# A change to a kernel

A Trainium2 kernel in Tile. Each change is traced through the code before it is run; then its result is given, and at the end why.

## The inputs

From the reference program:

~~~python
kernel_name = 'mk_seq_preln_d1_jaxref_r8_549cf1'
_drawn_inputs = setup_inputs
def setup_inputs(seed: int=0):
    np.random.seed(seed)
    _w = jnp.asarray
    def _L0_attn_setup():
        import jax, jax.numpy as jnp
        import numpy as np
        EPS = 1e-05
        HEADS = 16
        DIM_HEAD = 64
        SCALE = DIM_HEAD ** (-0.5)
        def _layernorm(x, g, b):
            mu = jnp.mean(x, axis=-1, keepdims=True)
            var = jnp.var(x, axis=-1, keepdims=True)
            return (x - mu) * jax.lax.rsqrt(var + EPS) * g + b
        key = jax.random.key(seed)
        ks = jax.random.split(key, 4)
        b, n, dim = (2, 256, 128)
        inner = HEADS * DIM_HEAD
        x = jax.random.normal(ks[0], (b, n, dim), dtype=jnp.float32)
        Wq = jax.random.normal(ks[1], (dim, inner), dtype=jnp.float32) * dim ** (-0.5)
        Wkv = jax.random.normal(ks[2], (dim, 2 * DIM_HEAD), dtype=jnp.float32) * dim ** (-0.5)
        Wo = jax.random.normal(ks[3], (inner, dim), dtype=jnp.float32) * inner ** (-0.5)
        return {'x': x, 'ln1_g': jnp.ones((dim,), jnp.float32), 'ln1_b': jnp.zeros((dim,), jnp.float32), 'Wq': Wq, 'Wkv': Wkv, 'Wo': Wo, 'ln2_g': jnp.ones((dim,), jnp.float32), 'ln2_b': jnp.zeros((dim,), jnp.float32)}
    _L0_attn_in = _L0_attn_setup()
    def _L0_ffn_setup():
        import jax, jax.numpy as jnp
        import numpy as np
        H = 128
        F = 512
        E = 8
        TOP_K = 2
        B, S = (1, 256)
        key = jax.random.key(seed)
        k0, k1, k2, k3 = jax.random.split(key, 4)
        hidden_states = jax.random.normal(k0, (B, S, H), dtype=jnp.float32)
        gate_w = jax.random.normal(k1, (E, H), dtype=jnp.float32) * 0.02
        gate_up_w = jax.random.normal(k2, (E, 2 * F, H), dtype=jnp.float32) * 0.02
        down_w = jax.random.normal(k3, (E, H, F), dtype=jnp.float32) * 0.02
        return {'hidden_states': hidden_states, 'gate_w': gate_w, 'gate_up_w': gate_up_w, 'down_w': down_w}
    _L0_ffn_in = _L0_ffn_setup()
    _d = {'L0_attn_x': _L0_attn_in['x'], 'L0_attn_ln1_g': _L0_attn_in['ln1_g'], 'L0_attn_ln1_b': _L0_attn_in['ln1_b'], 'L0_attn_Wq': _L0_attn_in['Wq'], 'L0_attn_Wkv': _L0_attn_in['Wkv'], 'L0_attn_Wo': _L0_attn_in['Wo'], 'L0_attn_ln2_g': _L0_attn_in['ln2_g'], 'L0_attn_ln2_b': _L0_attn_in['ln2_b'], 'L0_ffn_gate_w': _L0_ffn_in['gate_w'], 'L0_ffn_gate_up_w': _L0_ffn_in['gate_up_w'], 'L0_ffn_down_w': _L0_ffn_in['down_w']}
    _x0 = _d['L0_attn_x']
    _d['L0_attn_x'] = jax.random.normal(jax.random.fold_in(jax.random.key(seed), 1), (4, 512, 128), dtype=_x0.dtype)
    del _x0
    return _d
def setup_inputs(seed=0):
    import zlib
    import numpy as np
    out = dict(_drawn_inputs(seed))
    spreads = {'L0_attn_ln1_g': (1.0, 0.2),
     'L0_attn_ln1_b': (0.0, 0.1),
     'L0_attn_ln2_g': (1.0, 0.2),
     'L0_attn_ln2_b': (0.0, 0.1)}
    factors = {'L0_ffn_gate_w': 8.0, 'L0_ffn_gate_up_w': 8.0, 'L0_ffn_down_w': 8.0}
    for name, (base, spread) in spreads.items():
        noise = np.random.default_rng([zlib.crc32(name.encode()), seed]).standard_normal(out[name].shape)
        drawn = base * np.exp(spread * noise) if base else spread * noise
        out[name] = jnp.asarray(drawn.astype(out[name].dtype))
    for name, factor in factors.items():
        out[name] = (out[name] * factor).astype(out[name].dtype)
    return out
~~~

## The kernel

This version passes the check below.

~~~python
import math
from contextlib import ExitStack
import concourse.bass as bass
import concourse.tile as tile
from concourse import mybir
from concourse.masks import make_identity
from concourse._compat import with_exitstack
F32 = mybir.dt.float32
I32 = mybir.dt.int32
U32 = mybir.dt.uint32
AF = mybir.ActivationFunctionType
ALU = mybir.AluOpType
AX = mybir.AxisListType
EPS = 1e-05
HEADS = 16
DH = 64
SCALE = DH ** (-0.5)
TURN = 5
PE, REST = True, False
TOP_K = 2
WIDE = 128
ROW = 144
NONE = 8192
@with_exitstack
def tile_attention_then_moe(
    ctx: ExitStack,
    tc: tile.TileContext,
    x: bass.AP,
    g1: bass.AP,
    b1: bass.AP,
    wq: bass.AP,
    wkv: bass.AP,
    wo: bass.AP,
    g2: bass.AP,
    b2: bass.AP,
    gate_t: bass.AP,
    gu_t: bass.AP,
    down_t: bass.AP,
    out: bass.AP,
):
    nc = tc.nc
    P = 128
    B, S, D = x.shape
    NT = S // P
    NP = HEADS // 2
    E, F2 = gu_t.shape[1:]
    F = F2 // 2
    NF = F // P
    const = ctx.enter_context(tc.tile_pool(name="const", bufs=1))
    p2 = ctx.enter_context(tc.tile_pool(name="p2", bufs=2))
    p1 = ctx.enter_context(tc.tile_pool(name="p1", bufs=1))
    once = ctx.enter_context(tc.tile_pool(name="once", bufs=1))
    p6 = ctx.enter_context(tc.tile_pool(name="p6", bufs=7))
    p4 = ctx.enter_context(tc.tile_pool(name="p4", bufs=4))
    p9 = ctx.enter_context(tc.tile_pool(name="p9", bufs=9))
    p11 = ctx.enter_context(tc.tile_pool(name="p11", bufs=11))
    p3 = ctx.enter_context(tc.tile_pool(name="p3", bufs=3))
    small = ctx.enter_context(tc.tile_pool(name="small", bufs=4))
    ps_sc = ctx.enter_context(tc.tile_pool(name="ps_sc", bufs=2, space=bass.MemoryType.PSUM))
    ps_tp = ctx.enter_context(tc.tile_pool(name="ps_tp", bufs=3, space=bass.MemoryType.PSUM))
    ps_av = ctx.enter_context(tc.tile_pool(name="ps_av", bufs=1, space=bass.MemoryType.PSUM))
    N = B * S
    FULL = [
        max(0, ((b + 1) * S * TOP_K - E * (WIDE - 1) + WIDE - 1) // WIDE) for b in range(B - 1)
    ]
    STARTS = [0] + FULL
    TILES = STARTS[-1] + (N * TOP_K - STARTS[-1] * WIDE + E * (WIDE - 1)) // WIDE
    STARTS.append(TILES)
    spare = E * N
    dram = ctx.enter_context(tc.tile_pool(name="dram", bufs=1, space=bass.MemoryType.DRAM))
    slots = dram.tile([E * N + 2 * P, ROW], F32, tag="slots", name="slots")
    parts = dram.tile([TOP_K * N, D], F32, tag="parts", name="parts")
    xs = []
    for b in range(B):
        xb = const.tile([P, NT, D], F32, tag=f"x{b}", name=f"x{b}")
        nc.sync.dma_start(xb, x[b].rearrange("(p c) d -> p c d", p=P))
        xs.append(xb)
    g1_sb = const.tile([P, 1], F32, tag="g1", name="g1_sb")
    b1_sb = const.tile([P, 1], F32, tag="b1", name="b1_sb")
    nc.scalar.dma_start(g1_sb, g1.rearrange("(p o) -> p o", o=1))
    nc.scalar.dma_start(b1_sb, b1.rearrange("(p o) -> p o", o=1))
    wkk = const.tile([P, 2, DH], F32, tag="wkk", name="wkk")
    wv = const.tile([P, DH], F32, tag="wv", name="wv")
    for j in range(2):
        nc.scalar.dma_start(wkk[:, j, :], wkv[:, 0:DH])
    nc.scalar.dma_start(wv, wkv[:, DH : 2 * DH])
    wq_sb = const.tile([P, NP, P], F32, tag="wq", name="wq_sb")
    nc.scalar.dma_start(wq_sb, wq.rearrange("d (c i) -> d c i", i=P))
    wo_sb = const.tile([P, NP, D], F32, tag="wo", name="wo_sb")
    nc.sync.dma_start(wo_sb, wo.rearrange("(c p) d -> p c d", p=P))
    g2_sb = const.tile([P, D], F32, tag="g2", name="g2_sb")
    b2_sb = const.tile([P, D], F32, tag="b2", name="b2_sb")
    nc.sync.dma_start(g2_sb, g2.partition_broadcast(P))
    nc.sync.dma_start(b2_sb, b2.partition_broadcast(P))
    gate_sb = const.tile([P, E], F32, tag="gate", name="gate_sb")
    nc.sync.dma_start(gate_sb, gate_t)
    ident = const.tile([P, P], F32, tag="ident", name="ident")
    make_identity(nc, ident)
    neg_half = const.tile([P, NT], F32, tag="neg_half", name="neg_half")
    nc.gpsimd.memset(neg_half, -0.5)
    euler = const.tile([P, NT], F32, tag="euler", name="euler")
    nc.gpsimd.memset(euler, math.e)
    rank = const.tile([P, NT, E], F32, tag="rank", name="rank")
    for e in range(E):
        nc.gpsimd.memset(rank[:, :, e : e + 1], float(E - e))
    below = const.tile([P, 2, P], F32, tag="below", name="below")
    nc.gpsimd.memset(below, 1.0)
    nc.gpsimd.affine_select(
        below[:, 0, :], below[:, 0, :], [[1, P]], ALU.is_gt, 0.0, base=0, channel_multiplier=-1
    )
    def numbers(what, shape, pattern, base=0, channel=0):
        t = const.tile(shape, F32, tag=what, name=what)
        nc.gpsimd.iota(
            t, pattern, base=base, channel_multiplier=channel, allow_small_or_imprecise_dtypes=True
        )
        return t
    token = numbers("token", [P, B, NT], [[TOP_K * S, B], [1, NT]], base=-NONE, channel=TOP_K * NT)
    first = numbers("first", [P, E], [[N, E]])
    expert = numbers("expert", [P, E], [[1, E]])
    tile_no = numbers("tile_no", [P, TILES], [[1, TILES]])
    tile_at = numbers("tile_at", [P, TILES], [[WIDE, TILES]], base=-spare)
    full = numbers("full", [P, N // WIDE + 1], [[WIDE, N // WIDE + 1]])
    upto = const.tile([P, E, E], F32, tag="upto", name="upto")
    nc.gpsimd.memset(upto, 1.0)
    nc.gpsimd.affine_select(
        upto, upto, [[1, E], [-1, E]], ALU.is_ge, 0.0, base=0, channel_multiplier=0
    )
    some = const.tile([P, NT + 1, E], F32, tag="some", name="some")
    nc.gpsimd.memset(some, 0.0)
    free = const.tile([P, E], F32, tag="free", name="free")
    nc.gpsimd.tensor_copy(free, first)
    taken = const.tile([P, E], F32, tag="taken", name="taken")
    nc.gpsimd.tensor_copy(taken, first)
    gap = const.tile([1, 1], F32, tag="gap", name="gap")
    PER = 10
    assert WIDE <= 2 * P and (E * N + 2 * P) % (PER * P) == 0
    blank = p2.tile([P, PER, ROW], F32, tag="exT", name="blank")
    nc.gpsimd.memset(blank, 0.0)
    for g in range(0, (E * N + 2 * P) // P, PER):
        nc.sync.dma_start(
            slots[g * P : (g + PER) * P, :].rearrange("(g p) d -> p g d", p=P), blank
        )
    def moments(src, tag, twice=False, st=None):
        n = src.shape[1]
        if st is None:
            st = small.tile([P, n, 6], F32, tag="st", name=f"st_{tag}")
            for c in range(n):
                nc.vector.bn_stats(st[:, c, :], src[:, c, :])
            yield
        mv = small.tile([P, n, 2], F32, tag="mv", name=f"mv_{tag}")
        for c in range(n):
            nc.vector.bn_aggr(mv[:, c, :], st[:, c, :])
        ve = small.tile([P, n], F32, tag="ve", name=f"ve_{tag}")
        if twice:
            nc.vector.tensor_scalar(ve, mv[:, :, 1], 1.0 + EPS, EPS * EPS, ALU.mult, ALU.add)
        else:
            nc.vector.tensor_scalar_add(ve, mv[:, :, 1], EPS)
        rstd = small.tile([P, n], F32, tag="rstd", name=f"rstd_{tag}")
        nc.gpsimd.tensor_tensor(rstd, ve, neg_half[:, 0:n], ALU.pow)
        return mv, rstd
    def normalize(dst, src, tag, twice=False):
        mv, rstd = yield from moments(src, tag, twice)
        n = src.shape[1]
        less = small.tile([P, n], F32, tag="less", name=f"less_{tag}")
        nc.gpsimd.tensor_tensor(less, mv[:, :, 0], rstd, ALU.mult)
        nc.gpsimd.tensor_scalar_mul(less, less, -1.0)
        yield
        for c in range(n):
            nc.scalar.activation(
                dst[:, c, :], src[:, c, :], AF.Identity, bias=less[:, c : c + 1],
                scale=rstd[:, c : c + 1],
            )
    def pause(n):
        for _ in range(n):
            yield
    def apart(others, scatter):
        for other in others + (read if others is filled else []):
            tc.declare_no_dep(scatter.ins, other.ins, reason="each token's rows are its own")
        others.append(scatter)
        nc.gpsimd.memset(gap, 0.0)
    def follow(ins, scatters):
        for scatter in scatters:
            tc.add_manual_dep(
                ins.ins, scatter.ins.name,
                mybir.DependencyInfo(mybir.DependencyClass.Sync, mybir.DependencyReason.DATA),
                reason="reads what was scattered",
            )
    def project(b):
        xn = p2.tile([P, NT, D], F32, tag="ln", name=f"xn_{b}")
        yield from normalize(xn, xs[b], f"a{b}", twice=True)
        yield PE
        tp = ps_tp.tile([P, NT, P], F32, tag="tp", name=f"tp_x_{b}")
        for c in range(NT):
            nc.tensor.transpose(tp[:, c, :], xn[:, c, :], ident)
        xnT = p1.tile([P, NT, P], F32, tag="xnT", name=f"xnT_{b}")
        nc.vector.tensor_scalar(xnT, tp, g1_sb, b1_sb, ALU.mult, ALU.add)
        xnT_flat = xnT.rearrange("p c t -> p (c t)")
        yield PE
        kp = ps_tp.tile([P, S], F32, tag="tp", name=f"kp_{b}")
        nc.tensor.matmul(kp, wkk.rearrange("p j d -> p (j d)"), xnT_flat, start=True, stop=True)
        kT = p2.tile([P, S], F32, tag="kT", name=f"kT_{b}")
        nc.vector.tensor_copy(kT, kp)
        v = p2.tile([P, NT, DH], F32, tag="v", name=f"v_{b}")
        qT = []
        if b > 0:
            yield PE
        for c in range(NP):
            qp = ps_tp.tile([P, S], F32, tag="tp", name=f"qp_{b}_{c}")
            nc.tensor.matmul(qp, wq_sb[:, c, :], xnT_flat, start=True, stop=True)
            qT.append(p9.tile([P, S], F32, tag="qT", name=f"qT_{b}_{c}"))
            nc.scalar.mul(qT[c], qp, SCALE)
            qkv[b] = qT, kT, v
            yield PE
            if c == 0:
                vp = ps_tp.tile([P, NT, DH], F32, tag="tp", name=f"vp_{b}")
                for t in range(NT):
                    nc.tensor.matmul(vp[:, t, :], xnT[:, t, :], wv, start=True, stop=True)
                nc.vector.tensor_copy(v, vp)
                yield PE
    def scores(b, p, t):
        qT, kT, _ = qkv[b]
        sc = ps_sc.tile([P, 2, S], F32, tag="sc", name=f"sc_{b}_{p}_{t}")
        for j in range(2):
            half = slice(j * DH, (j + 1) * DH)
            nc.tensor.matmul(
                sc[:, j, :], qT[p][half, t * P : (t + 1) * P], kT[half, :], start=True, stop=True
            )
        return sc
    def largest(b, p, t, sc):
        nmax = small.tile([P, 2], F32, tag="nmax", bufs=6, name=f"nmax_{b}_{p}_{t}")
        nc.vector.tensor_reduce(nmax, sc, AX.X, ALU.max, negate=True)
        return sc, nmax
    def weigh(b, p, t, sc, nmax):
        ex = p6.tile([P, 2, S], F32, tag="ex", name=f"ex_{b}_{p}_{t}")
        den = small.tile([P, 2], F32, tag="den", bufs=6, name=f"den_{b}_{p}_{t}")
        for j in range(2):
            nc.scalar.activation(
                ex[:, j, :], sc[:, j, :], AF.Exp, bias=nmax[:, j : j + 1],
                accum_out=den[:, j : j + 1],
            )
        return ex, den
    def divide(b, p, t, ex, den):
        rden = small.tile([P, 2], F32, tag="rden", bufs=6, name=f"rden_{b}_{p}_{t}")
        nc.vector.reciprocal(rden, den)
        nc.gpsimd.tensor_scalar_mul(ex[:, 0, :], ex[:, 0, :], rden[:, 0:1])
        nc.vector.tensor_scalar_mul(ex[:, 1, :], ex[:, 1, :], rden[:, 1:2])
    def turn(b, p, t, ex, exT):
        copies = []
        for j in range(2):
            tp = ps_tp.tile([P, NT, P], F32, tag="tp", name=f"tp_{b}_{p}_{t}_{j}")
            for c in range(NT):
                nc.tensor.transpose(tp[:, c, :], ex[:, j, c * P : (c + 1) * P], ident)
            copies.append((exT[:, j, :, t * P : (t + 1) * P], tp))
        return copies
    def values(b, p, exT, oT):
        v = qkv[b][2]
        av = ps_av.tile([P, S], F32, tag="av", name=f"av_{b}_{p}")
        for c in range(NT):
            for j in range(2):
                nc.tensor.matmul(
                    av[j * DH : (j + 1) * DH, :], v[:, c, :], exT[:, j, c, :],
                    start=(c == 0), stop=(c == NT - 1),
                )
            if c < NT - 1:
                yield
        oT[p] = p11.tile([P, S], F32, tag="oT", name=f"oT_{b}_{p}")
        nc.scalar.copy(oT[p], av)
        if p == NP - 1:
            others.append([output(b, oT), PE])
        yield
    def output(b, oT):
        late = b == B - 1
        y = p2.tile([P, NT, D], F32, tag="y", name=f"y_at_{b}")
        if late:
            st = small.tile([P, NT, 6], F32, tag="st", name=f"st_c{b}")
        nc.gpsimd.tensor_tensor(
            xs[b], xs[b], b2_sb.unsqueeze(1).to_broadcast([P, NT, D]), ALU.add
        )
        for t in range(NT):
            yp = ps_tp.tile([P, D], F32, tag="tp", name=f"yp_{b}_{t}")
            for c in range(NP):
                nc.tensor.matmul(
                    yp, oT[c][:, t * P : (t + 1) * P], wo_sb[:, c, :],
                    start=(c == 0), stop=(c == NP - 1),
                )
            nc.scalar.copy(y[:, t, :], yp)
            if late and t > 0:
                nc.vector.bn_stats(st[:, t - 1, :], y[:, t - 1, :])
            yield PE if t < NT - 1 else REST
        if late:
            nc.vector.bn_stats(st[:, NT - 1, :], y[:, NT - 1, :])
            yield from pause(1)
            yield from between_late(b, y, st)
        else:
            yield from between(b, y)
        yield from route(b, *hs.pop(b))
    def advance(queue, on_pe=None):
        for row in list(queue):
            while on_pe is None or row[1] == on_pe:
                try:
                    row[1] = next(row[0]) or REST
                except StopIteration:
                    queue.remove(row)
                    break
                return
    def attention():
        steps = [
            (b, p, t) for b in range(B) for p in range(NP) for t in range(NT)
        ]
        end = len(steps)
        held, exTs, oTs, rows, aheads = {}, {}, {}, [], []
        tiles = experts()
        aheads.append([project(0), REST])
        while 0 not in qkv:
            advance(aheads)
        def score(i):
            held[i] = largest(*steps[i], scores(*steps[i]))
        def softmax(i):
            held[i] = weigh(*steps[i], *held[i])
        def pieces(on_pe):
            advance(others, on_pe if i < end else None)
            advance(aheads, on_pe)
        for i in range(0, end + TURN, 2):
            if 0 < i <= end:
                divide(*steps[i - 1], *held[i - 1])
            if i % (NP * NT) == 10 and steps[i][0] + 1 < B:
                b = steps[i][0] + 1
                aheads.append([project(b), REST])
            if i < end:
                score(i)
                score(i + 1)
            else:
                next(tiles)
            pieces(True)
            if i < NP:
                advance(aheads, True)
            for s in (i - TURN, i - TURN + 1):
                copies = []
                if 0 <= s < end:
                    b, p, t = steps[s]
                    if t == 0:
                        exTs[b, p] = p2.tile([P, 2, NT, S], F32, tag="exT", name=f"exT_{b}_{p}")
                    copies = turn(b, p, t, held.pop(s)[0], exTs[b, p])
                    nc.scalar.copy(*copies[0])
                    if s == i - TURN:
                        nc.vector.tensor_copy(*copies[1])
                    if t == NT - 1:
                        oT = oTs.setdefault(b, [None] * NP)
                        rows.append([values(b, p, exTs.pop((b, p)), oT), REST])
                if i < end:
                    softmax(s + TURN)
                if s > i - TURN and copies:
                    nc.scalar.copy(*copies[1])
            pieces(False)
            if i >= end:
                next(tiles)
            advance(rows)
            advance(rows)
            if i < end:
                divide(*steps[i], *held[i])
            pieces(False)
            if i in (end - 4, end - 2):
                next(tiles)
        while rows:
            advance(rows)
        for _ in tiles:
            advance(others)
    def between(g, y):
        yn = p2.tile([P, NT, D], F32, tag="ln2", name=f"yn_{g}")
        yield from normalize(yn, y, f"c{g}")
        yield
        nc.gpsimd.tensor_tensor(yn, yn, g2_sb.unsqueeze(1).to_broadcast([P, NT, D]), ALU.mult)
        yield
        nc.gpsimd.tensor_tensor(xs[g], xs[g], yn, ALU.add)
        yield
        hn = p2.tile([P, NT, ROW], F32, tag="hn", name=f"hn_{g}")
        yield from normalize(hn[:, :, 0:D], xs[g], f"d{g}")
        yield PE
        hs[g] = hn, turned(g, hn)
        yield PE
    def between_late(g, y, st):
        mv, rstd = yield from moments(y, f"c{g}", st=st)
        yield
        xg = xs[g]
        yn = p2.tile([P, NT, D], F32, tag="ln2", name=f"yn_{g}")
        for c in range(NT):
            nc.vector.scalar_tensor_tensor(
                yn[:, c, :], y[:, c, :], mv[:, c, 0:1], g2_sb, ALU.subtract, ALU.mult
            )
        yield
        yield from pause(1)
        for c in range(NT):
            nc.vector.scalar_tensor_tensor(
                xg[:, c, :], yn[:, c, :], rstd[:, c : c + 1], xg[:, c, :], ALU.mult, ALU.add
            )
        yield
        hn = p2.tile([P, NT, ROW], F32, tag="hn", name=f"hn_{g}")
        mv, rstd = yield from moments(xg, f"d{g}")
        yield from pause(2)
        for c in range(NT):
            nc.vector.tensor_scalar(
                hn[:, c, 0:D], xg[:, c, :], mv[:, c, 0:1], rstd[:, c : c + 1],
                ALU.subtract, ALU.mult,
            )
        yield from pause(1)
        yield PE
        hs[g] = hn, turned(g, hn)
        yield from pause(1)
        yield PE
    def turned(g, hn):
        tp = ps_tp.tile([P, NT, P], F32, tag="tp", name=f"tp_h_{g}")
        for c in range(NT):
            nc.tensor.transpose(tp[:, c, :], hn[:, c, 0:D], ident)
        hT = p1.tile([P, NT, P], F32, tag="hT", name=f"hT_{g}")
        nc.vector.tensor_copy(hT, tp)
        return hT
    def route(g, hn, hT):
        n = NT
        late = g == B - 1
        def t1(what):
            return small.tile([P, n], F32, tag=what, name=f"{what}_{g}")
        def t8(what):
            return small.tile([P, n, E], F32, tag=what, name=f"{what}_{g}")
        def wide(a):
            return a.unsqueeze(2).to_broadcast([P, n, E])
        hits = small.tile([P, TOP_K, n, E], F32, tag="hits", bufs=2, name=f"hits_{g}")
        def first_largest(a, m, what, hit):
            eq, r = t8("eq_" + what), t1("r_" + what)
            nc.vector.tensor_tensor(eq, a, wide(m), ALU.is_equal)
            nc.vector.tensor_tensor(eq, eq, rank[:, 0:n, :], ALU.mult)
            nc.vector.tensor_reduce(r, eq, AX.X, ALU.max)
            nc.vector.tensor_tensor(hit, eq, wide(r), ALU.is_equal)
        lp = ps_tp.tile([P, n, E], F32, tag="tp", name=f"lp_{g}")
        for c in range(n):
            nc.tensor.matmul(lp[:, c, :], hT[:, c, :], gate_sb, start=True, stop=True)
        yield
        lmax, lg = t1("lmax"), t8("lg")
        nc.vector.tensor_reduce(lmax, lp, AX.X, ALU.max)
        nc.vector.tensor_tensor(lg, lp, wide(lmax), ALU.subtract)
        first_largest(lp, lmax, "a", hits[:, 0])
        yield
        rest, second = t8("rest"), t1("second")
        nc.vector.scalar_tensor_tensor(rest, hits[:, 0], -3e38, lg, ALU.mult, ALU.add)
        nc.vector.tensor_reduce(second, rest, AX.X, ALU.max)
        power = t1("power")
        nc.gpsimd.tensor_tensor(power, euler, second, ALU.pow)
        first_largest(rest, second, "b", hits[:, 1])
        yield
        top = t8("top")
        nc.vector.tensor_tensor(top, hits[:, 0], hits[:, 1], ALU.add)
        for c in range(n):
            nc.vector.tensor_tensor(some[:, c + 1], some[:, c], top[:, c], ALU.add)
        yield
        weight = small.tile([P, TOP_K, n], F32, tag="weight", name=f"weight_{g}")
        both = t1("both")
        nc.vector.tensor_scalar_add(both, power, 1.0)
        nc.vector.reciprocal(weight[:, 0], both)
        nc.vector.tensor_tensor(weight[:, 1], weight[:, 0], power, ALU.mult)
        won = small.tile([P, TOP_K, n, E], F32, tag="won", bufs=2, name=f"won_{g}")
        for k in range(TOP_K):
            nc.vector.tensor_tensor(won[:, k], hits[:, k], wide(weight[:, k]), ALU.mult)
        nc.vector.tensor_tensor(hn[:, :, D : D + E], won[:, 0], won[:, 1], ALU.add)
        row = t8("row")
        nc.vector.tensor_tensor(row, top, wide(token[:, g, :]), ALU.mult)
        nc.vector.scalar_tensor_tensor(
            hn[:, :, D + E :], hits[:, 1], float(NT), row, ALU.mult, ALU.add
        )
        if late:
            yield from pause(1)
        yield PE
        cp = ps_tp.tile([P, 2, E], F32, tag="tp", name=f"cp_{g}")
        for i in range(2):
            nc.tensor.matmul(cp[:, i], below[:, i, :], some[:, n], start=True, stop=True)
        yield
        base, at = small.tile([P, E], F32, tag="base", name=f"base_{g}"), t8("at")
        nc.vector.tensor_tensor(base, free, cp[:, 0], ALU.add)
        nc.vector.tensor_tensor(
            at, some[:, 0:n], base.unsqueeze(1).to_broadcast([P, n, E]), ALU.add
        )
        nc.vector.tensor_tensor(free, free, cp[:, 1], ALU.add)
        hit_at = small.tile([P, TOP_K, n, E], F32, tag="hit_at", bufs=2, name=f"hit_at_{g}")
        nc.vector.tensor_tensor(
            hit_at, hits, at.unsqueeze(1).to_broadcast([P, TOP_K, n, E]), ALU.mult
        )
        slot = small.tile([P, TOP_K, n], F32, tag="slot", bufs=2, name=f"slot_{g}")
        nc.vector.tensor_reduce(slot, hit_at, AX.X, ALU.add)
        index = small.tile([P, TOP_K, n], U32, tag="index", bufs=2, name=f"index_{g}")
        nc.vector.tensor_copy(index, slot)
        planning = plan(g)
        for c in range(n):
            for k in range(TOP_K):
                yield
                apart(filled, nc.gpsimd.indirect_dma_start(
                    slots, bass.IndirectOffsetOnAxis(ap=index[:, k, c : c + 1], axis=0),
                    hn[:, c, :], None,
                ))
                if c * TOP_K + k < 4:
                    next(planning, None)
        for _ in planning:
            pass
    def plan(g):
        T = STARTS[g + 1] - STARTS[g]
        if T == 0:
            return
        last = g == B - 1
        def t8(what, n):
            return once.tile([P, n, E], F32, tag=what, name=f"{what}_{g}")
        def t1(what):
            return once.tile([P, E], F32, tag=what, name=f"{what}_{g}")
        def over(a, n):
            return a.unsqueeze(1).to_broadcast([P, n, E])
        def across(a, n):
            return a.unsqueeze(2).to_broadcast([P, a.shape[1], n])
        count = t1("count")
        nc.vector.tensor_tensor(count, free, taken, ALU.subtract)
        most = N // WIDE
        more = once.tile([P, E, most], F32, tag="more", name=f"more_{g}")
        nc.vector.tensor_tensor(
            more, across(count, most),
            full[:, 0 if last else 1 :][:, 0:most].unsqueeze(1).to_broadcast([P, E, most]),
            ALU.is_gt if last else ALU.is_ge,
        )
        need = t1("need")
        nc.vector.tensor_reduce(need, more, AX.X, ALU.add)
        sums = t8("sums", E)
        nc.vector.tensor_tensor(sums, over(need, E), upto, ALU.mult)
        ends = t1("ends")
        nc.vector.tensor_reduce(ends, sums, AX.X, ALU.add)
        yield
        begins = t1("begins")
        nc.vector.tensor_tensor(begins, ends, need, ALU.subtract)
        mine = const.tile([P, T, E], F32, tag=f"mine{g}", name=f"mine_{g}")
        past = t8("past", T)
        no = tile_no[:, 0:T]
        nc.vector.tensor_tensor(mine, across(no, E), over(begins, T), ALU.is_ge)
        nc.vector.tensor_tensor(past, across(no, E), over(ends, T), ALU.is_ge)
        nc.vector.tensor_tensor(mine, mine, past, ALU.subtract)
        yield
        shift = t1("shift")
        nc.vector.scalar_tensor_tensor(shift, begins, -float(WIDE), taken, ALU.mult, ALU.add)
        which = once.tile([P, 2, T], F32, tag="which", name=f"which_{g}")
        nc.vector.tensor_tensor(past, mine, over(expert, T), ALU.mult)
        nc.vector.tensor_reduce(which[:, 0, :], past, AX.X, ALU.add)
        yield
        where = t8("where", T)
        nc.vector.tensor_tensor(where, across(tile_at[:, 0:T], E), over(shift, T), ALU.add)
        nc.vector.tensor_tensor(where, where, mine, ALU.mult)
        nc.vector.tensor_reduce(which[:, 1, :], where, AX.X, ALU.add)
        nc.vector.tensor_scalar_add(which[:, 1, :], which[:, 1, :], float(spare))
        table = const.tile([P, 2, T], I32, tag=f"table{g}", name=f"table_{g}")
        nc.vector.tensor_copy(table, which)
        if not last:
            tiles = t1("tiles")
            nc.vector.tensor_reduce(tiles, mine.rearrange("p t e -> p e t"), AX.X, ALU.add)
            nc.vector.scalar_tensor_tensor(taken, tiles, float(WIDE), taken, ALU.mult, ALU.add)
        yield
        for t in range(T):
            plans[STARTS[g] + t] = (
                mine[:, t : t + 1, :], table[0:1, 0, t : t + 1], table[0:1, 1, t : t + 1],
                list(filled),
            )
    def experts():
        NCH = WIDE // P
        GF = S // WIDE
        def value(at, most):
            return nc.values_load(
                at, engines=[mybir.EngineType.SP], min_val=0, max_val=most,
                skip_runtime_bounds_check_because="plan() bounds it: a tile is of an expert or spare",
            )
        got = {}
        def load(t):
            while t not in plans:
                assert others
                advance(others)
            mine, e_at, slot_at, scatters = plans[t]
            e = value(e_at, E - 1)
            at = value(slot_at, spare)
            gu = p4.tile([P, F2], F32, tag="gu", name=f"gu_{t}")
            dn = p4.tile([P, NF, D], F32, tag="down", name=f"down_{t}")
            xt = p4.tile([P, NCH, ROW], F32, tag="xt", name=f"xt_{t}")
            rows = nc.sync.dma_start(
                xt, slots[bass.ds(at, WIDE), :].rearrange("(c p) d -> p c d", p=P)
            )
            follow(rows, scatters)
            for scatter in filled[len(scatters) :]:
                tc.declare_no_dep(rows.ins, scatter.ins, reason="to slots that no tile has yet")
            read.append(rows)
            nc.sync.dma_start(gu, gu_t[:, bass.ds(e, 1), :].rearrange("p o f -> p (o f)"))
            nc.sync.dma_start(dn, down_t[:, bass.ds(e, 1)].rearrange("p o f d -> p (o f) d"))
            got[t] = xt, gu, dn
        def prepare(t):
            xt, gu, dn = got[t]
            tp = ps_tp.tile([P, NCH, P], F32, tag="tp", name=f"tp_e_{t}")
            for c in range(NCH):
                nc.tensor.transpose(tp[:, c, :], xt[:, c, 0:D], ident)
            xT = p2.tile([P, NCH * P], F32, tag="xeT", name=f"xeT_{t}")
            nc.scalar.copy(xT, tp.rearrange("p c t -> p (c t)"))
            of = small.tile([P, NCH, 2, E], F32, tag="of", name=f"of_{t}")
            nc.vector.tensor_tensor(
                of, xt[:, :, D:].rearrange("p c (i e) -> p c i e", i=2),
                plans[t][0].unsqueeze(1).to_broadcast([P, NCH, 2, E]), ALU.mult,
            )
            w = small.tile([P, NCH, 2], F32, tag="w", name=f"w_{t}")
            nc.vector.tensor_reduce(w, of, AX.X, ALU.add)
            row = small.tile([P, NCH], U32, tag="row", name=f"row_{t}")
            nc.vector.tensor_scalar_add(row, w[:, :, 1], float(NONE))
            act = p2.tile([P, NF, WIDE], F32, tag="act", name=f"act_{t}")
            got[t] = xT, gu, dn, w, row, act
        def up(t, f0):
            xT, gu, act = got[t][0], got[t][1], got[t][5]
            ps = ps_sc.tile([P, 2, GF, WIDE], F32, tag="sc", name=f"gu_{t}_{f0}")
            for g in range(GF):
                for j in range(2):
                    at = j * F + (f0 + g) * P
                    nc.tensor.matmul(
                        ps[:, j, g, :], gu[:, at : at + P], xT, start=True, stop=True
                    )
            yield
            ge = p3.tile([P, GF, WIDE], F32, tag="ge", name=f"ge_{t}_{f0}")
            nc.scalar.activation(ge, ps[:, 0], AF.Gelu)
            nc.vector.tensor_tensor(act[:, f0 : f0 + GF, :], ge, ps[:, 1], ALU.mult)
        def down(t):
            _, _, dn, w, row, act = got.pop(t)
            ps = ps_tp.tile([P, NCH, D], F32, tag="tp", name=f"dn_{t}")
            for c in range(NCH):
                for f in range(NF):
                    nc.tensor.matmul(
                        ps[:, c, :], act[:, f, c * P : (c + 1) * P], dn[:, f, :],
                        start=(f == 0), stop=(f == NF - 1),
                    )
            y = p3.tile([P, NCH, D], F32, tag="ye", name=f"ye_{t}")
            nc.vector.tensor_tensor(
                y, ps, w[:, :, 0:1].to_broadcast([P, NCH, D]), ALU.mult
            )
            for c in range(NCH):
                apart(added, nc.gpsimd.indirect_dma_start(
                    parts, bass.IndirectOffsetOnAxis(ap=row[:, c : c + 1], axis=0),
                    y[:, c, :], None, bounds_check=TOP_K * N - 1, oob_is_err=False,
                ))
        def ahead(t):
            for u in (t + 1, t + 2):
                if u < TILES and u not in loaded and (u in plans or u == t + 1):
                    load(u)
                    loaded.add(u)
        loaded = set()
        ahead(-1)
        yield
        ahead(0)
        prepare(0)
        yield
        for t in range(TILES):
            yield from up(t, 0)
            yield
            halves = range(S // WIDE, NF, S // WIDE)
            if t + 1 < TILES and not halves:
                if t + 1 not in loaded:
                    ahead(t)
                prepare(t + 1)
            if t > 0:
                down(t - 1)
                ahead(t)
                yield
            if t + 1 < TILES and halves:
                prepare(t + 1)
            for f0 in halves:
                yield from up(t, f0)
                yield
        down(TILES - 1)
        both = parts.rearrange("(b p r) d -> b p r d", b=B, p=P)
        yy = p2.tile([P, B, TOP_K * NT, D], F32, tag="exT", name="yy")
        for b in range(B):
            follow(nc.sync.dma_start(yy[:, b], both[b]), added)
        for b in range(B):
            for k in range(TOP_K):
                nc.vector.tensor_tensor(
                    xs[b], xs[b], yy[:, b, k * NT : (k + 1) * NT], ALU.add
                )
            nc.scalar.dma_start(out[b].rearrange("(p c) d -> p c d", p=P), xs[b])
    hs, qkv, plans, others = {}, {}, {}, []
    filled, added = [], []
    read = []
    with tc.manual_schedule():
        attention()
_OUT = ((4, 512, 128), "float32")
def kernel(**inputs):
    import numpy as _np
    import concourse.bacc as _bacc
    import concourse.tile as _tile
    from concourse import mybir as _mybir
    from concourse.bass_utils import run_bass_kernel_spmd as _run
    def given(name):
        return _np.asarray(inputs["L0_" + name])
    gate_up, down = given("ffn_gate_up_w"), given("ffn_down_w")
    E, D, F = down.shape
    laid = {
        "x": given("attn_x"),
        "ln1_g": given("attn_ln1_g"),
        "ln1_b": given("attn_ln1_b"),
        "wq": given("attn_Wq"),
        "wkv": given("attn_Wkv"),
        "wo": given("attn_Wo"),
        "ln2_g": given("attn_ln2_g"),
        "ln2_b": given("attn_ln2_b"),
        "gate_t": given("ffn_gate_w").T,
        "gate_up_t": gate_up.transpose(2, 0, 1),
        "down_t": down.transpose(0, 2, 1).reshape(E, F // 128, 128, D).transpose(2, 0, 1, 3),
    }
    nc = _bacc.Bacc("TRN2", target_bir_lowering=False, num_devices=1)
    arrays, args = {}, []
    for name, a in laid.items():
        a = _np.ascontiguousarray(a)
        arrays[f"in_{name}_dram"] = a
        args.append(nc.dram_tensor(f"in_{name}_dram", a.shape, _mybir.dt.from_np(a.dtype), kind="ExternalInput").ap())
    args.append(nc.dram_tensor("out_0_dram", _OUT[0], _mybir.dt.from_np(_np.dtype(_OUT[1])), kind="ExternalOutput").ap())
    with _tile.TileContext(nc) as tc:
        tile_attention_then_moe(tc, *args)
    r = _run(nc, [arrays], core_ids=[0])
    return r.results[0]["out_0_dram"]
~~~

## The check

Each version is built for the chip and then run in the instruction-level simulator with its race detector on. The run must end, and the outputs must be finite and agree with the reference within bounds. A version can fail by a data race, a semaphore race, a deadlock, NaN or inf, wrong values, a read of memory that it has not written, or a refusal by the build. The simulator fills memory that was never written with NaN and refuses most reads of bytes that still belong to an earlier tile. Tile gives a tile its slot at its first write; tiles of one tag take their slots in the order in which the code first writes them, while other ready work may be reordered; a deadlock over slots is found when the kernel is built. The race detector takes semaphore waits and drains, with what follows from them, as order. Queue order serves between TensorE's matmuls and transposes, except in the row-tile case below; on another engine it does not order a compute instruction's write after an earlier compute instruction's read, whatever the distance. It also counts as data races, when nothing orders them, two engines on one PSUM bank and 32-partition quadrant, reads included; two matmuls from different row tiles of one tiling mode into one bank and quadrant; and two Pool instructions in which different Q7 cores both read or both write the same 16 partitions, the cores being counted from each operand's start partition. A wait on an engine's compute instruction covers its earlier compute instructions. Most reads of SBUF or PSUM bytes last written under another tensor's name are refused, padding included.

## Change 1, to the kernel above

~~~diff
--- before.py
+++ after.py
@@ -19,6 +19,7 @@
 PE, REST = True, False
 TOP_K = 2
 WIDE = 128
+SETS = 4
 ROW = 144
 NONE = 8192
 @with_exitstack
@@ -63,7 +64,7 @@
     FULL = [
         max(0, ((b + 1) * S * TOP_K - E * (WIDE - 1) + WIDE - 1) // WIDE) for b in range(B - 1)
     ]
-    STARTS = [0] + FULL
+    STARTS = [0, 0] + FULL[1:]
     TILES = STARTS[-1] + (N * TOP_K - STARTS[-1] * WIDE + E * (WIDE - 1)) // WIDE
     STARTS.append(TILES)
     spare = E * N
@@ -117,8 +118,6 @@
     token = numbers("token", [P, B, NT], [[TOP_K * S, B], [1, NT]], base=-NONE, channel=TOP_K * NT)
     first = numbers("first", [P, E], [[N, E]])
     expert = numbers("expert", [P, E], [[1, E]])
-    tile_no = numbers("tile_no", [P, TILES], [[1, TILES]])
-    tile_at = numbers("tile_at", [P, TILES], [[WIDE, TILES]], base=-spare)
     full = numbers("full", [P, N // WIDE + 1], [[WIDE, N // WIDE + 1]])
     upto = const.tile([P, E, E], F32, tag="upto", name="upto")
     nc.gpsimd.memset(upto, 1.0)
@@ -494,7 +493,7 @@
                     slots, bass.IndirectOffsetOnAxis(ap=index[:, k, c : c + 1], axis=0),
                     hn[:, c, :], None,
                 ))
-                if c * TOP_K + k < 4:
+                if c * TOP_K + k < 5:
                     next(planning, None)
         for _ in planning:
             pass
@@ -527,27 +526,45 @@
         ends = t1("ends")
         nc.vector.tensor_reduce(ends, sums, AX.X, ALU.add)
         yield
+        no = once.tile([P, T], F32, tag="no", name=f"no_{g}")
+        n = 0
+        for r in range(SETS):
+            mine_too = len(range(r, T, SETS))
+            nc.gpsimd.iota(
+                no[:, r::SETS], [[1, mine_too]], base=n, channel_multiplier=0,
+                allow_small_or_imprecise_dtypes=True,
+            )
+            n += mine_too
         begins = t1("begins")
         nc.vector.tensor_tensor(begins, ends, need, ALU.subtract)
         mine = const.tile([P, T, E], F32, tag=f"mine{g}", name=f"mine_{g}")
         past = t8("past", T)
-        no = tile_no[:, 0:T]
         nc.vector.tensor_tensor(mine, across(no, E), over(begins, T), ALU.is_ge)
         nc.vector.tensor_tensor(past, across(no, E), over(ends, T), ALU.is_ge)
         nc.vector.tensor_tensor(mine, mine, past, ALU.subtract)
         yield
         shift = t1("shift")
         nc.vector.scalar_tensor_tensor(shift, begins, -float(WIDE), taken, ALU.mult, ALU.add)
-        which = once.tile([P, 2, T], F32, tag="which", name=f"which_{g}")
+        nc.vector.tensor_scalar_add(shift, shift, -float(spare))
+        which = once.tile([P, 3, T], F32, tag="which", name=f"which_{g}")
         nc.vector.tensor_tensor(past, mine, over(expert, T), ALU.mult)
         nc.vector.tensor_reduce(which[:, 0, :], past, AX.X, ALU.add)
         yield
         where = t8("where", T)
-        nc.vector.tensor_tensor(where, across(tile_at[:, 0:T], E), over(shift, T), ALU.add)
+        nc.vector.scalar_tensor_tensor(
+            where, across(no, E), float(WIDE), over(shift, T), ALU.mult, ALU.add
+        )
         nc.vector.tensor_tensor(where, where, mine, ALU.mult)
         nc.vector.tensor_reduce(which[:, 1, :], where, AX.X, ALU.add)
         nc.vector.tensor_scalar_add(which[:, 1, :], which[:, 1, :], float(spare))
-        table = const.tile([P, 2, T], I32, tag=f"table{g}", name=f"table_{g}")
+        yield
+        other = t8("other", T - SETS)
+        nc.vector.scalar_tensor_tensor(
+            other, mine[:, 0 : T - SETS, :], 0.0, mine[:, SETS:, :], ALU.is_equal, ALU.mult
+        )
+        nc.vector.memset(which[:, 2, 0:SETS], 1.0)
+        nc.vector.tensor_reduce(which[:, 2, SETS:], other, AX.X, ALU.add)
+        table = const.tile([P, 3, T], I32, tag=f"table{g}", name=f"table_{g}")
         nc.vector.tensor_copy(table, which)
         if not last:
             tiles = t1("tiles")
@@ -556,7 +573,7 @@
         yield
         for t in range(T):
             plans[STARTS[g] + t] = (
-                mine[:, t : t + 1, :], table[0:1, 0, t : t + 1], table[0:1, 1, t : t + 1],
+                mine[:, t : t + 1, :], [table[0:1, i, t : t + 1] for i in range(3 if t >= SETS else 2)],
                 list(filled),
             )
     def experts():
@@ -568,15 +585,22 @@
                 skip_runtime_bounds_check_because="plan() bounds it: a tile is of an expert or spare",
             )
         got = {}
+        sets = [
+            (
+                const.tile([P, F2], F32, tag=f"gu{i}", name=f"gu_{i}"),
+                const.tile([P, NF, D], F32, tag=f"down{i}", name=f"down_{i}"),
+            )
+            for i in range(SETS)
+        ]
         def load(t):
             while t not in plans:
                 assert others
                 advance(others)
-            mine, e_at, slot_at, scatters = plans[t]
-            e = value(e_at, E - 1)
-            at = value(slot_at, spare)
-            gu = p4.tile([P, F2], F32, tag="gu", name=f"gu_{t}")
-            dn = p4.tile([P, NF, D], F32, tag="down", name=f"down_{t}")
+            _, given, scatters = plans[t]
+            e = value(given[0], E - 1)
+            at = value(given[1], spare)
+            new = {"cond": value(given[2], 1)} if len(given) > 2 else {}
+            gu, dn = sets[t % SETS]
             xt = p4.tile([P, NCH, ROW], F32, tag="xt", name=f"xt_{t}")
             rows = nc.sync.dma_start(
                 xt, slots[bass.ds(at, WIDE), :].rearrange("(c p) d -> p c d", p=P)
@@ -585,8 +609,12 @@
             for scatter in filled[len(scatters) :]:
                 tc.declare_no_dep(rows.ins, scatter.ins, reason="to slots that no tile has yet")
             read.append(rows)
-            nc.sync.dma_start(gu, gu_t[:, bass.ds(e, 1), :].rearrange("p o f -> p (o f)"))
-            nc.sync.dma_start(dn, down_t[:, bass.ds(e, 1)].rearrange("p o f d -> p (o f) d"))
+            nc.sync.dma_start(
+                gu, gu_t[:, bass.ds(e, 1), :].rearrange("p o f -> p (o f)"), **new
+            )
+            nc.sync.dma_start(
+                dn, down_t[:, bass.ds(e, 1)].rearrange("p o f d -> p (o f) d"), **new
+            )
             got[t] = xt, gu, dn
         def prepare(t):
             xt, gu, dn = got[t]
~~~

### Trace

1. The diff, hunk by hunk.
- `SETS = 4` is a new constant.
- `STARTS = [0, 0] + FULL[1:]` changes the tile ranges of the plans.
- `tile_no` and `tile_at` are removed, with two Pool iotas.
- `< 5` gives five planning steps among the scatters.
- `no` is a new tile in pool `once`, tag "no", [P, T], written by four strided iotas.
- `shift` takes `-spare`; `which` and `table` grow to 3 rows; `where` becomes a scalar_tensor_tensor; `other` and the flag row `which[:, 2]` are new.
- `plans[...]` becomes a 3-tuple with a list of table cells.
- `gu` and `dn` move from pool `p4` (4 slots per tag) to four const sets; the weight DMAs get `cond`.

2. Tile counts. S=512, B=4, N=2048, E=8, WIDE=128. FULL[b] = ((b+1)·1024 − 1016 + 127)//128: 135//128 = 1, 1159//128 = 9, 2183//128 = 17. The new STARTS is [0, 0, 9, 17]. TILES = 17 + (4096 − 2176 + 1016)//128 = 17 + 22 = 39, as before. T per group is 0, 9, 8, 22. `plan(0)` returns at `if T == 0`, and `next(planning, None)` tolerates that. In group 1, 2048 rows are filled and none taken, so the full tiles number at least ceil((2048 − 1016)/128) = 9. In group 2, at least 17 full tiles exist in total with 9 taken, so at least 8 remain. No tile of groups 1 and 2 is spare. In group 3, 1920 rows remain and need at most 22 tiles.

3. `no`. For T=9, r=0 has 3 positions (0, 4, 8) with values 0, 1, 2; r=1 gives positions 1, 5 the values 3, 4; r=2 gives 2, 6 the values 5, 6; r=3 gives 3, 7 the values 7, 8. This is a permutation of 0..8, and every column is written. For T=8 each r has 2 positions. For T=22 the counts are 6, 6, 5, 5, with bases 0, 6, 12, 17. The pattern count equals the slice length each time. The four iotas write disjoint columns of SBUF from Pool, each starting at partition 0, so the same cores write the same partitions. Tag "no" has one slot; `no_1` is last read by `where` in plan(1), before `no_2` is written, so no cycle over the slot arises.

4. Does the permutation keep the slot addresses right? Before: where = 128·t − spare + shift. After: `no·128 + (shift − spare)`, with shift = taken − 128·begins. After `* mine`, the reduce and `+ spare`, the address is taken + 128·(no − begins), or `spare` for a tile with no expert. All values stay below 2^15 and are exact in fp32. `taken` grows by the sum of `mine` over positions, which a permutation leaves unchanged. The addresses hold.

5. The flag row. Positions t and t+4 of one group have consecutive `no`. `other = (mine[t] == 0) * mine[t+4]`, summed over E, is 1 when tile t+4 has an expert that tile t lacks, otherwise 0. Columns 0..3 are set by `memset(which[:, 2, 0:SETS], 1.0)`, and columns 4.. by the reduce, of width T−4 = 5, 4, 18. So `tensor_copy(table, which)` reads only written bytes. The slices `mine[:, 0:T-4, :]` and `mine[:, 4:, :]` are contiguous and both start at partition 0.

6. Does a skipped load find the right weights in `sets[t % SETS]`? The set goes by the global t, the flag by the local position. Global t = STARTS[g] + local, so local and local−4 differ by 4 globally and share a set. Group 1: t=0..3 load without a condition; t=4 shares set 0 with t=0. Group 2 starts at 9: locals 0..3 are t=9..12, sets 1, 2, 3, 0, with `range(... 2)` and hence no `cond`. Group 3 starts at 17 in the same way. The last tile, t=38, is local 21, set 2, behind t=34. With flag 0 and a real expert, tile t−4 has the same expert, and by induction the set holds it. A spare tile has flag 0 and keeps finite older weights; its `of` is multiplied by a zero `mine`, so row = NONE = 8192 > 4095 and the scatter drops it through `bounds_check`. Spare tiles have the largest `no`, so no real tile follows a spare one within a set. Every set is first written by an unconditional load.

7. Order of overwrites. `gu` of set t%4 is read by `up(t)` and `dn` by `down(t)`. In the loop trip t, `down(t-1)` is traced before `ahead(t)`, which loads up to t+2 and overwrites the set of t−2, already finished. The other call, `if t + 1 not in loaded: ahead(t)`, comes before `down(t-1)` and loads t+1 and t+2, into the sets of t−3 and t−2; `down(t-2)` was traced in trip t−1. At the start `ahead(-1)` and `ahead(0)` load tiles 0..2. Each write to a const tile thus follows in trace order all reads of the old content, and Tile tracks these reads and writes per tile.

8. The conditional DMA. `dma_start(..., cond=value(given[2], 1))` uses a value loaded on SP, the issuing engine, bounded 0..1. The builder's handling of `cond` is not printed, and the Trainium skill does not say how a skipped DMA signals its semaphore. The printed lines give no fault here. The flag's sense, 1 for a new expert under the name `new`, matches a load done when the condition is true. SP holds three values per tile instead of two, each used only within `load`.

9. Trace-time flow. plan now has five yields before it sets `plans`; the five `next` calls stop at the fifth, and `for _ in planning` finishes after the eighth scatter, as the passing code does with four and four. `list(filled)` therefore holds all scatters up to that group, which is what `follow(rows, scatters)` needs. `ahead(-1)` runs at i = 124, when route(1) has long been traced, and `load` advances `others` when a plan is missing. `prepare` still reads `plans[t][0]`, which is `mine`. The removed names `tile_no` and `tile_at` have no remaining use, and their iotas carried no wait for others.

10. Space. The p4 tags "gu" (4 KiB × 4) and "down" (2 KiB × 4) give way to const tiles of the same 24 KiB. New: `other` 18·8·4 = 576 bytes, `no` 88 bytes, a third row in `which` and three tables; removed: two 156-byte tiles, `mine0` and `table0`. Growth is under 1 KiB; PSUM is unchanged.

11. Weighing. No certain fault was found. The riskiest new access is the read of `gu` and `dn` after a skipped load; it is closed by `gu, dn = sets[t % SETS]` together with `range(3 if t >= SETS else 2)`. The remaining risk is the builder's treatment of `cond` and register pressure on SP. The forecast is a pass.

Verdict before the run: it passes the check (chance of passing: 72 in 100).

### Result

The version passed the check. It also gave the right result on a Trainium2 chip.

## Why change 1 passed

A near version read memory that it had not written, or went out of bounds:

~~~text
RuntimeError: Attempt to read data for sbuf tensor gu_7_5075 (id: 885) accessed memory that's potentially conflicting with
  - gu_3_4785 (line 596, id: 836)
~~~

From that version to this one:

~~~diff
--- before.py
+++ after.py
@@ -586,4 +586,11 @@
             )
         got = {}
+        sets = [
+            (
+                const.tile([P, F2], F32, tag=f"gu{i}", name=f"gu_{i}"),
+                const.tile([P, NF, D], F32, tag=f"down{i}", name=f"down_{i}"),
+            )
+            for i in range(SETS)
+        ]
         def load(t):
             while t not in plans:
@@ -594,6 +601,5 @@
             at = value(given[1], spare)
             new = {"cond": value(given[2], 1)} if len(given) > 2 else {}
-            gu = p4.tile([P, F2], F32, tag="gu", name=f"gu_{t}")
-            dn = p4.tile([P, NF, D], F32, tag="down", name=f"down_{t}")
+            gu, dn = sets[t % SETS]
             xt = p4.tile([P, NCH, ROW], F32, tag="xt", name=f"xt_{t}")
             rows = nc.sync.dma_start(
~~~

The weight loads are now skipped when `cond` is 0, so a matmul in `up` or `down` may read weights that an earlier tile's DMA wrote. Two lines keep that right. `gu, dn = sets[t % SETS]` makes tiles t and t+4 use one const tensor under one name. `range(3 if t >= SETS else 2)` makes the first four tiles of each group load unconditionally (t=0..3, 9..12, 17..20), so no group's first load into a set depends on a flag.

The near version allocated a fresh `p4.tile(... name=f"gu_{t}")` for each tile. Tile 7 has `no` 8 and tile 3 has `no` 7, consecutive in group 1. The message fits a flag of 0, likely the same expert: the load was skipped, so `gu_7_5075` was never written, and its read met bytes still belonging to `gu_3_4785`. The rule comes from the check and the message: most reads of bytes last written under another tensor's name are refused. The same `p4.tile` lines stand in the passing kernel, where every tile's DMA is unconditional and writes it before `up` reads it. The near version on a chip: not run. This version gave the right result there.

The trace in hindsight. The forecast was right. Step 6 decided it: it tied the skipped load to `sets[t % SETS]` and to the unconditional first four loads of each group, the risk the near version exposed. FULL 1, 9, 17, TILES 39, T 0, 9, 8, 22, i = 124 and the 24 KiB all recount. Step 6 overstates one point: a spare tile among the first four of group 3, as t=20 with `no` 17 may be, does not keep older weights but loads expert 0 without a condition, which is equally harmless. Step 8 rested on the builder's handling of `cond`, which is not printed, and read the flag's sense from the name `new`, a guess. The pass and the chip result settle, for these inputs, the `cond` completion, the flag's sense and the register doubt of step 11.

To carry over. When a load into SBUF becomes conditional so that a skip reuses earlier data, check that the destination is one persistent tile shared by the writer and the later reader, not a fresh pool tile per iteration. Check also that the first load into each such tile is unconditional.
